# A change to a kernel

A Trainium2 kernel in Tile. Each change is traced through the code before it is run; then its result is given, and at the end why.

## The inputs

From the reference program:

~~~python
kernel_name = 'mk_xattn_seq_d4_seqx_r8_5ddc14'
~~~

The reference program's inputs, by name, type and shape:

~~~text
x: float32 [4, 256, 256]
ctx_2048: float32 [4, 256, 256]
mask_BxS2_bf1: bool [4, 256]
mask_BxS2_ik0: int32 [4, 256]
mask_Bx1xSxS2_ff0: float32 [4, 1, 256, 256]
L0_xattn_ln1_scale: float32 [256]
L0_xattn_ln1_offset: float32 [256]
L0_xattn_wq1: float32 [256, 2048]
L0_xattn_bq1: float32 [2048]
L0_xattn_wk1: float32 [256, 2048]
L0_xattn_bk1: float32 [2048]
L0_xattn_wv1: float32 [256, 2048]
L0_xattn_bv1: float32 [2048]
L0_xattn_wo1: float32 [2048, 256]
L0_xattn_bo1: float32 [256]
L0_xattn_bias_k1: float32 [1, 1, 16, 128]
L0_xattn_bias_v1: float32 [1, 1, 16, 128]
L0_xattn_ln2_scale: float32 [256]
L0_xattn_ln2_offset: float32 [256]
L0_xattn_wq2: float32 [256, 2048]
L0_xattn_bq2: float32 [2048]
L0_xattn_wk2: float32 [256, 2048]
L0_xattn_bk2: float32 [2048]
L0_xattn_wv2: float32 [256, 2048]
L0_xattn_bv2: float32 [2048]
L0_xattn_wo2: float32 [2048, 256]
L0_xattn_bo2: float32 [256]
L0_xattn_bias_k2: float32 [1, 1, 16, 128]
L0_xattn_bias_v2: float32 [1, 1, 16, 128]
L0_xattn_ln_mlp_scale: float32 [256]
L0_xattn_ln_mlp_offset: float32 [256]
L0_xattn_w_fc1: float32 [256, 1024]
L0_xattn_b_fc1: float32 [1024]
L0_xattn_w_fc2: float32 [1024, 256]
L0_xattn_b_fc2: float32 [256]
L1_xattn_ln1_w: float32 [256]
L1_xattn_ln1_b: float32 [256]
L1_xattn_q_w: float32 [256, 256]
L1_xattn_q_b: float32 [256]
L1_xattn_k_w: float32 [256, 256]
L1_xattn_k_b: float32 [256]
L1_xattn_v_w: float32 [256, 256]
L1_xattn_v_b: float32 [256]
L1_xattn_cproj_w: float32 [256, 256]
L1_xattn_cproj_b: float32 [256]
L1_xattn_ln2_w: float32 [256]
L1_xattn_ln2_b: float32 [256]
L1_xattn_fc_w: float32 [256, 1024]
L1_xattn_fc_b: float32 [1024]
L1_xattn_proj_w: float32 [1024, 256]
L1_xattn_proj_b: float32 [256]
L2_xattn_q_w: float32 [256, 256]
L2_xattn_q_b: float32 [256]
L2_xattn_kv_w: float32 [256, 512]
L2_xattn_kv_b: float32 [512]
L2_xattn_out_w: float32 [256, 256]
L2_xattn_out_b: float32 [256]
L2_xattn_postnorm_w: float32 [256]
L2_xattn_mlp_w1: float32 [256, 1024]
L2_xattn_mlp_b1: float32 [1024]
L2_xattn_mlp_w2: float32 [1024, 256]
L2_xattn_mlp_b2: float32 [256]
L3_xattn_Wq: float32 [256, 256]
L3_xattn_bq: float32 [256]
L3_xattn_Wk: float32 [256, 64]
L3_xattn_bk: float32 [64]
L3_xattn_Wv: float32 [256, 64]
L3_xattn_bv: float32 [64]
L3_xattn_Wo: float32 [256, 256]
L3_xattn_bo: float32 [256]
L3_xattn_gamma: float32 [256]
L3_xattn_beta: float32 [256]
~~~

## The kernel

This version passes the check below. Parts that the changes do not touch are left out, as marked.

~~~python
import math
from contextlib import ExitStack
import concourse.bass as bass
import concourse.tile as tile
from concourse import mybir
from concourse.masks import make_identity
from concourse._compat import with_exitstack
F32 = mybir.dt.float32
AF = mybir.ActivationFunctionType
ALU = mybir.AluOpType
AX = mybir.AxisListType
PSUM = bass.MemoryType.PSUM
P = 128
B, S, D = 4, 256, 256
NT = B * S // P
# ... lines 16 to 26 left out
_CS = {}
for _n, _r in _CS_PARTS:
    _CS[_n] = (sum(r for _, r in _CS_PARTS[: len(_CS)]), _r)
_CS_ROWS = sum(r for _, r in _CS_PARTS)
# ... lines 31 to 37 left out
_RB = {}
# ... lines 39 to 42 left out
def kernel_body(ctx: ExitStack, tc: tile.TileContext, a: dict, out: bass.AP):
    nc = tc.nc
    const = ctx.enter_context(tc.tile_pool(name="const", bufs=1))
    xp = ctx.enter_context(tc.tile_pool(name="xp", bufs=3))
    hp = ctx.enter_context(tc.tile_pool(name="hp", bufs=1))
    sm = ctx.enter_context(tc.tile_pool(name="sm", bufs=4))
# ... lines 49 to 71 left out
    X = xp.tile([P, NT, D], F32, tag="X", name="X0")
# ... lines 73 to 76 left out
    craw = xp.tile([P, NT, D], F32, tag="X", name="craw")
    for i in range(2):
        nc.scalar.dma_start(craw[:, 4 * i : 4 * i + 4, :], c_t[:, 4 * i : 4 * i + 4, :])
    def columns(rows, n, name):
        pt = bank("pj")
        nc.tensor.transpose(pt[:, :n], rows, ident[:n, :n])
        cols = const.tile([P, n], F32, tag=name, name=name)
# ... lines 84 to 86 left out
    for i in range(2):
        rows = sm.tile([_C0_ROWS, P], F32, tag="rows", name=f"rows{i}", bufs=2)
        nc.gpsimd.dma_start(rows, a[f"cols{i + 1}"])
        cols0.append(columns(rows, _C0_ROWS, f"cols0_{i}"))
    rows = sm.tile([_CS_ROWS + 2, P], F32, tag="rows", name="rows_s", bufs=2)
# ... lines 92 to 98 left out
    def col(name):
        at, n = _CS[name]
# ... lines 101 to 103 left out
    def row(name):
        at, n = _RB[name]
# ... lines 106 to 116 left out
    SHIFT, HIDDEN = (16, 0), (17, 1)
    def feature_major(src, dst, half, scale=None, offset=None):
# ... lines 119 to 133 left out
    def ln_stats(src, eps):
        mv = sm.tile([P, NT, 2], F32, tag="mv", name="mv")
        for tt in range(NT):
            st = sm.tile([P, nc.vector.BN_STATS_DIM], F32, tag="st", name="st")
# ... lines 138 to 143 left out
    def layer_norm_T(src, scale, offset):
        mv, rstd = ln_stats(src, eps5)
        hT = hp.tile([P, 2, NT * P], F32, tag="hT", name="hT")
        for half in range(2):
            xn = [l0.tile([P, D], F32, tag="xn", name="xn", bufs=6) for _ in range(4)]
            for i in range(4):
                tt = 4 * half + i
# ... lines 151 to 157 left out
        dst = xp.tile([P, NT, D], F32, tag="X", name=f"X_{name}")
        for tt in range(NT):
# ... lines 160 to 167 left out
    NG, HG = 4, 4
# ... lines 169 to 171 left out
    with tc.tile_pool(name="l0", bufs=2) as l0:
        for li in range(2):
            n = li + 1
            cols = cols0[li]
# ... lines 176 to 180 left out
            for hg in range(NG):
# ... lines 182 to 192 left out
                at = _C0["bias_v"] + hg * HG
# ... lines 194 to 198 left out
                for bp in range(2):
                    tok = slice(bp * 512, (bp + 1) * 512)
                    V = l0.tile([P, 4, 512], F32, tag="V", name="V")
                    for i in range(4):
                        pt = bank("pj")
                        at = (4 * bp + i) * P
                        for k in range(2):
                            nc.tensor.matmul(
                                pt, ctxT[:, k, at : at + P], wv[:, k, :], start=(k == 0), stop=(k == 1)
                            )
                        nc.vector.tensor_tensor(V[:, i, :], pt, bvb, ALU.add)
                    qT = l0.tile([P, HG, 512], F32, tag="qT", name="qT")
                    kT = l0.tile([P, HG, 2, S + 1], F32, tag="kT", name="kT")
                    for h in range(HG):
# ... lines 213 to 217 left out
                        nc.vector.tensor_scalar(
                            qT[:, h, :], pt, cols[:, _C0["bq"] + hh : _C0["bq"] + hh + 1], QS,
# ... lines 220 to 224 left out
                        nc.scalar.activation(
                            kT[:, h, :, :S], pt.rearrange("p (b s) -> p b s", b=2), AF.Identity,
                            bias=cols[:, _C0["bk"] + hh : _C0["bk"] + hh + 1],
                        )
                    for bb in range(2):
                        at = _C0["bias_k"] + hg * HG
                        nc.gpsimd.tensor_copy(kT[:, :, bb, S], cols[:, at : at + HG])
                    for bb in range(2):
                        b = 2 * bp + bb
                        E = []
                        for qt in range(2):
                            e = l0.tile([P, HG, S + 1], F32, tag="E", name="E", bufs=4)
                            nm = sm.tile([P, HG], F32, tag="nm", name="nm")
                            rs = sm.tile([P, HG], F32, tag="rs", name="rs")
                            for h in range(HG):
                                pt = bank("s")
                                at = bb * S + qt * P
                                nc.tensor.matmul(
                                    pt[:, : S + 1], qT[:, h, at : at + P], kT[:, h, bb, :],
                                    start=True, stop=True,
                                )
                                nc.vector.tensor_reduce(
                                    nm[:, h : h + 1], pt[:, : S + 1], AX.X, ALU.max, negate=True
                                )
                                nc.scalar.activation(
                                    e[:, h, :], pt[:, : S + 1], AF.Exp,
                                    bias=nm[:, h : h + 1], accum_out=rs[:, h : h + 1],
                                )
                            rinv = sm.tile([P, HG], F32, tag="rinv", name="rinv")
# ... lines 254 to 258 left out
                            E.append(e)
                        cT = l0.tile([P, HG, S], F32, tag="cT", name="cT")
                        for h in range(HG):
                            pt = bank("et")
                            for kc in range(2):
                                for qt in range(2):
                                    nc.tensor.transpose(
                                        pt[:, kc * S + qt * P : kc * S + (qt + 1) * P],
                                        E[qt][:, h, kc * P : (kc + 1) * P], ident,
                                    )
                            eT = l0.tile([P, 2, S], F32, tag="eT", name="eT", bufs=3)
                            evac(eT.rearrange("p k q -> p (k q)"), pt)
                            pt = bank("o")
                            for kc in range(2):
                                nc.tensor.matmul(
                                    pt[:, :S], V[:, 2 * bb + kc, h * P : (h + 1) * P], eT[:, kc, :],
                                    start=(kc == 0), stop=(kc == 1),
                                )
                            evac_plus(
                                cT[:, h, :], pt[:, :S],
                                cols[:, _C0["bias_v"] + hg * HG + h : _C0["bias_v"] + hg * HG + h + 1],
                            )
                        pt = bank("o")
                        for qt in range(2):
                            q = slice(qt * P, (qt + 1) * P)
                            for h in range(HG):
                                nc.tensor.matmul(
                                    pt[:, qt * D : (qt + 1) * D], cT[:, h, q], wo[:, h, :],
# ... lines 287 to 290 left out
            X = Xn
    late = ctx.enter_context(tc.tile_pool(name="late", bufs=1))
    def late_tile(shape, tag, dtype=F32):
        return late.tile(shape, dtype, tag=tag, name=tag)
# ... lines 295 to 300 left out
    te, ve, se, ge, dma = (Pinned(e) for e in (nc.tensor, nc.vector, nc.scalar, nc.gpsimd, nc.sync))
    def pe(out, lhsT, rhs, start, stop, **more):
        te.matmul(out, lhsT, rhs, start=start, stop=stop, **more)
    def turn(out, src):
        te.transpose(out, src, ident)
    EXP, GELU, GELU_TANH = 6, 10, 11
    class Ring:
        def __init__(self, tiles):
            self.free = [(0.0, i, t) for i, t in enumerate(tiles)]
            self.n = len(tiles)
        def when(self, n):
            return sorted(self.free)[n - 1][0] if len(self.free) >= n else None
        def take(self):
            self.free.sort()
            return self.free.pop(0)
        def give(self, item, when):
            self.free.append((when, item[1], item[2]))
    class Post:
        def __init__(self, engines, ns, run, table=None, gives=()):
            self.engines, self.us, self.run, self.table, self.gives = engines, ns / 1e3, run, table, gives
    class Task:
        def __init__(self, b, shape, us, run, after=(), takes=(), posts=(), gives=(), lag=0.0, pair=None):
            self.b, self.shape, self.us, self.run = b, shape, us, run
            self.after = [t for t in after if t is not None]
            self.takes, self.posts, self.gives = takes, posts, gives
            self.lag, self.pair = lag, pair
            self.done = self.level = None
            self.then = []
            for t in self.after:
                t.then.append(self)
            tasks.append(self)
    tasks = []
# ... lines 333 to 339 stand in the diff
            w.append(late_tile([P, 2, n], f"w{layer}{part}"))
            dma.dma_start(w[-1], a[name].rearrange("(k p) n -> p k n", p=P))
        return w
    w1 = load_w(1, *((f"L1_xattn_{k}_w", D) for k in ("q", "k", "v", "cproj")))
    mlp_w1 = late_tile([P, 2, 1024], "f1"), late_tile([P, 8, D], "f2")
    fetch_mlp(mlp_w1, "L1_xattn_fc_w", "L1_xattn_proj_w")
    w2 = load_w(2, ("L2_xattn_q_w", D), ("L2_k_w", D), ("L2_v_w", D), ("L2_xattn_out_w", D))
# ... lines 347 to 358 stand in the diff
    PLUS = ring_of(2, [P, S], "plus")
    PO = [Ring([None, None]) for _ in range(2)]
    v_holds = {}
    raws = {1: late_tile([P, S], "mraw1", mybir.dt.uint8), 2: late_tile([P, S], "mraw2", mybir.dt.int32)}
    def Xb(b):
        return X[:, 2 * b : 2 * b + 2, :]
    def copied(dst, src, n, gives=()):
        def run(e):
            ve.tensor_copy(dst(), src()) if e == "DVE" else se.copy(dst(), src())
        return Post(("DVE", "ACT"), 420 if n == 256 else 680, run, gives=gives)
    def affine(dst, src, scale, bias, gives=()):
        def run(e):
            if e == "DVE":
                if scale is not None and bias is not None:
                    ve.tensor_scalar(dst(), src(), scale, bias, ALU.mult, ALU.add)
                elif scale is not None:
                    ve.tensor_scalar(dst(), src(), scale, None, ALU.mult)
                else:
                    ve.tensor_scalar(dst(), src(), bias, None, ALU.add)
            elif bias is None:
                se.activation(dst(), src(), AF.Copy, scale=scale)
            else:
                se.activation(dst(), src(), AF.Identity, bias=bias, scale=1.0 if scale is None else scale)
        return Post(("DVE", "ACT"), 500, run, gives=gives)
    def plus_row_to(b, after, dst, name):
        def run(e):
            for i in range(2):
                ge.tensor_tensor(dst()[:, i, :], dst()[:, i, :], row(name), ALU.add)
# ... lines 387 to 394 stand in the diff
                    ve.bn_stats(s, src()[:, i, :])
                    ve.bn_aggr(mv[:, i, :], s)
                else:
                    ve.tensor_tensor_reduce(
                        st["xn"]()[:, i, :], src()[:, i, :], src()[:, i, :], 1.0, 0.0, ALU.mult, ALU.add,
                        accum_out=mv[:, i, 1:2],
                    )
            if mean:
                ve.tensor_scalar(v, mv[:, :, 1], eps, None, ALU.add)
# ... lines 404 to 415 stand in the diff
            ve.tensor_tensor(r, r, h, ALU.mult)
            st["apply"](mv, r)
        def normal(mv, r):
            for i in range(2):
                to = st["xn"]()[:, i, :]
                if mean:
                    ve.tensor_scalar(to, src()[:, i, :], mv[:, i, 0:1], r[:, i : i + 1], ALU.subtract, ALU.mult)
                else:
                    ve.tensor_scalar(to, src()[:, i, :], r[:, i : i + 1], None, ALU.mult)
        st.setdefault("apply", normal)
        t = Task(b, None, 0, None, after, takes=take, posts=[Post(("DVE",), 1100, stats)])
        t = Task(b, None, 0, None, [t], posts=[Post(("ACT",), 450, root, EXP)])
        return Task(b, None, 0, None, [t], posts=[Post(("DVE",), 1200, apply)])
    def transposed(b, after, src, st, scale=None, offset=None, gives=()):
        u = {}
        def run():
            pt = u["pt"][2]
            for fc in range(2):
                for i in range(2):
                    turn(pt[:, fc * S + i * P : fc * S + (i + 1) * P], src()[:, i, fc * P : (fc + 1) * P])
        posts = []
        for fc in range(2):
# ... lines 438 to 441 left out
            give = [(PS, u, "pt")] if fc else []
            if scale is None:
                posts.append(copied(dst, part, 256, give))
            else:
                posts.append(
                    affine(dst, part, scale[:, fc : fc + 1], offset[:, fc : fc + 1] if offset is not None else None, give)
                )
        return Task(b, "full", 0.45, run, after, takes=[(PS, u, "pt"), (HTs, st, "hT")], posts=posts, gives=gives)
    shift_tiles = [[], []]
    for i in range(4):
        t = late_tile([P, 2, P], f"shift{i}")
        nc.gpsimd.memset(t, 0.0)
        nc.gpsimd.memset(t.rearrange("p a (s c) -> p a s c", c=32)[:, :, :, HIDDEN[i % 2]], -1.0)
        shift_tiles[i % 2].append(t)
    SHIFTS = [Ring(t) for t in shift_tiles]
    class Layer:
        def __init__(self, key, w, bq, bk, bv, scale, sources, given):
# ... lines 459 to 463 left out
            self.NCK = self.NK // P
            self.sel = sel8 if key == 3 else sel16
            nh = self.nh
            self.selq = late_tile([P, nh], f"selq{key}")
            nc.gpsimd.tensor_scalar(self.selq, self.sel, scale, None, ALU.mult)
            self.bqx = late_tile([P, 2, nh], f"bqx{key}")
            self.bkx = bk if key == 3 else late_tile([P, 2, 2], f"bkx{key}")
# ... lines 471 to 478 left out
            if key != 3:
# ... lines 480 to 485 left out
                raw = late_tile([P, B * S // P], f"hraw{key}", dtype=dtype)
                with nc.allow_non_contiguous_dma(reason="a mask, once"):
                    nc.gpsimd.dma_start(raw, mask.rearrange("o (c p) -> p (o c)", p=P))
                self.hide = late_tile([P, B * S // P], f"hide{key}")
                nc.gpsimd.tensor_scalar(self.hide, raw, 0.0, HIDE, ALU.is_equal, ALU.mult)
    def attention(L, b, after, hTs, dst, dst_after, weights_at):
        key, hd, nh, NK, NCK = L.key, L.hd, L.nh, L.NK, L.NCK
        st = {}
        n = D // hd if key != 3 else 8
# ... lines 495 to 498 left out
        if key == 3:
            def fetch(e):
                dma.dma_start(st["m"][2], L.given[b, 0].rearrange("(c p) s -> p c s", p=P))
            masks = Task(b, None, 0, None, after, takes=[(M3, st, "m")], posts=[Post(("SP",), 100, fetch)], lag=4.0)
        else:
            def fetch(e):
                ge.dma_start(raws[key], L.given[0][:, b * S : (b + 1) * S].to_broadcast([P, S]))
            def hidden(e):
                ge.tensor_scalar(st["hide_r"][2], raws[key], 0.0, HIDE, ALU.is_equal, ALU.mult)
            t = Task(b, None, 0, None, after, takes=[(HIDES, st, "hide_r")], posts=[Post(("POOL",), 700, fetch)], lag=3.0)
            masks = Task(b, None, 0, None, [t], posts=[Post(("POOL",), 1000, hidden)])
        def queries(t, after, q):
# ... lines 511 to 514 left out
            posts = [
                affine(
                    lambda g=g: q["qm"]()[:, g, :], lambda: u["pt"][2][:, :S], L.selq[:, g : g + 1],
                    L.bqx[:, t, g : g + 1], [(PS, u, "pt")] if g == nh - 1 else [],
# ... lines 519 to 521 left out
            takes = [(PS, u, "pt"), (QK, q, "qk")] + ([(OT, st, "oT")] if t == 0 else [])
            return Task(b, "full", 0.86, run, after, takes=takes, posts=posts)
        def keys(t, after, q, give):
# ... lines 525 to 532 left out
            gives = [(PS, u, "pt")]
            if key == 3:
                posts = [affine(lambda: q["kx"](), lambda: u["pt"][2][:, :S], None, L.bkx[:, t : t + 1], gives)]
                return Task(b, "full", 0.86, run, after, takes=[(PS, u, "pt")], posts=posts)
            pl, posts, ready = {}, [], []
            for g in range(2):
                def plus(e, g=g):
                    ge.tensor_scalar(
# ... lines 541 to 547 left out
                last = t == 1 and g == 1
                ready.append(
                    Task(
                        b, None, 0, None, [masks], takes=[(PLUS, pl, g)], posts=[Post(("POOL",), 560, plus)],
                        gives=[(HIDES, st, "hide_r")] if last else [],
                    )
                )
                posts.append(Post(("DVE",), 480, add, gives=[(PLUS, pl, g)] + (gives if key == 1 and g else [])))
                if key == 2:
                    posts.append(
                        affine(
                            lambda g=g: q["kx"]()[:, g, S:], lambda: u["pt"][2][:, S : 2 * S], sel16[:, g : g + 1],
                            L.bkx[:, t, g : g + 1], gives if g else [],
                        )
                    )
            return Task(
                b, "full", 0.86 * len(L.sources), run, after + ready, takes=[(PS, u, "pt")], posts=posts, gives=give
            )
        def values(si, after, give):
            u = {}
            def fill(e):
                V = st[f"V{si}"][2]
                if v_holds.get(st[f"V{si}"][1]) == (key == 3):
                    return
                v_holds[st[f"V{si}"][1]] = key == 3
                ge.memset(V, 0.0 if key == 3 else 1.0)
                if key == 3:
                    ge.memset(V[:, :, 16 : 16 + 32 * n].rearrange("p j (v c) -> p j v c", c=32)[:, :, :, 8:16], 1.0)
# ... lines 576 to 582 left out
            def add(e, j):
                ve.tensor_tensor(
                    st[f"V{si}"][2][:, j, 16 : 16 + 32 * n].rearrange("p (v c) -> p v c", c=32)[:, :, :hd],
# ... lines 586 to 588 left out
            t = Task(b, None, 0, None, after, takes=[(VV, st, f"V{si}")], posts=[Post(("POOL",), 600, fill)])
            posts = [
                Post(("DVE",), 430, lambda e, j=j: add(e, j), gives=[(PS, u, "pt")] if j else []) for j in range(2)
            ]
            us = 1.73 if key != 3 else 0.6
            return Task(b, "full", us, run, [t], takes=[(PS, u, "pt")], posts=posts, gives=give)
        qs, ks = [], []
        for t in range(2):
            q = {"shift": {}}
            q["qm"] = lambda q=q: q["qk"][2][:, : nh * S].rearrange("p (g s) -> p g s", g=nh)
            if key == 3:
                q["kx"] = lambda q=q: q["qk"][2][:, nh * S : nh * S + S]
            else:
                q["kx"] = lambda q=q: q["qk"][2][:, nh * S : nh * S + 2 * NK].rearrange("p (g s) -> p g s", g=2)
            qs.append(q)
        from_hT = []
        ready = []
        for t in range(2):
            tq = queries(t, after, qs[t])
            tk = keys(t, [tq], qs[t], [])
            from_hT += [tq, tk]
            ready.append([tq, tk])
        vs = [values(si, after, []) for si in range(len(L.sources))]
        from_hT += vs
        Task(b, None, 0, None, from_hT, gives=[(HTs, hTs, "hT")])
        def ending(u, t, V_task):
            w = {}
            def turns():
# ... lines 617 to 620 left out
            def quotients(e):
                pt, xo = w["pt"][2], w["xo"][2]
                rs = sm.tile([P, 2, 2, 8], F32, tag="rs3", name="rs3")
                for r in range(2):
# ... lines 625 to 634 left out
                    else:
                        m = pt.rearrange("p (a r s c) -> p a r s c", a=2, r=2, c=32)[:, :, r, :, :]
                        ve.reciprocal(rs[:, :, r, :4], m[:, :, :, 16 * (1 - r)])
                        ve.tensor_tensor(
                            xo.rearrange("p a (s r d) -> p a r s d", r=2, d=16)[:, :, r],
                            m[:, :, :, 16 * r : 16 * r + 16],
                            rs[:, :, r, :4].rearrange("p a (s o) -> p a s o", o=1).to_broadcast([P, 2, 4, 16]),
                            ALU.mult,
# ... lines 643 to 649 stand in the diff
                    turn(w["p2"][2][:, qt * P : (qt + 1) * P], w["xo"][2][:, qt, :])
            return Task(
                b, "full", 0.25, back, [t1], takes=[(PS, w, "p2")], gives=[(XO, w, "xo")],
                posts=[copied(lambda: st["oT"][2][:, t, :], lambda: w["p2"][2][:, :S], 256, [(PS, w, "p2")])],
            )
        def saved(u):
            return copied(
                lambda: u["c"][2].rearrange("p r q -> p (r q)"), lambda: u["po"][2], 512,
                [(PS, u, "po"), (PO[key == 3], u, "pm")],
            )
        def unit8(t, q):
# ... lines 661 to 667 stand in the diff
                        for qt in range(2):
                            for i in range(2):
                                r = slice(64 * pair + 32 * i, 64 * pair + 32 * i + 32)
                                pe(
                                    v[i][2][:, qt * S : (qt + 1) * S],
                                    q["qm"]()[r, j, qt * P : (qt + 1) * P], q["kx"]()[r, :], True, True,
# ... lines 674 to 698 stand in the diff
                                to = v["eq", i][2][:, qt, :]
                                se.activation(to, to, AF.Exp, bias=v["nm", i][:, qt : qt + 1], scale=-1.0)
                        def turns(i=i, v=v):
                            for kc in range(2):
                                for qt in range(2):
                                    turn(
                                        v["t", i][2][:, kc * S + qt * P : kc * S + (qt + 1) * P],
                                        v["eq", i][2][:, qt, kc * P : (kc + 1) * P],
                                    )
                        tx = Task(b, None, 0, None, [ts], posts=[Post(("ACT",), 1000, exps, EXP)])
# ... lines 709 to 718 stand in the diff
                                gives=[(EQ, v, ("eq", i))],
                            )
                        )
                def weighted(j=j):
                    r, j2 = divmod(j, 2)
                    for kc in range(2):
                        for s in range(4):
# ... lines 726 to 739 stand in the diff
        def unit16(t, q):
            u = {"e": {}}
            per = 512 // NK
# ... lines 743 to 748 stand in the diff
                        def maxima(g=g, q0=q0, pair=pair, v=v):
                            for a in range(per):
                                for i in range(2):
                                    r = slice(64 * pair + 32 * i, 64 * pair + 32 * i + 32)
                                    pe(
                                        v[i][2][:, a * NK : (a + 1) * NK],
                                        q["qm"]()[r, g, (q0 + a) * P : (q0 + a + 1) * P], q["kx"]()[r, g, :], True, True,
                                    )
                                yield
                        def most(e, i, g=g, q0=q0, pair=pair, v=v):
                            rows = q["shift"][g][2].rearrange("p a (s c) -> p a s c", c=32)[:, :, :, SHIFT[g]]
                            ve.tensor_reduce(
# ... lines 761 to 771 stand in the diff
                                ],
                            )
                        )
                v = {}
                def turns(g=g, v=v):
                    for qt in range(2):
                        turn(v["pt"][2][:, qt * P : (qt + 1) * P], q["shift"][g][2][:, qt, :])
                def shift(e, g=g, v=v):
                    ve.tensor_tensor(q["qx"][2][:, g, :], q["qm"]()[:, g, :], v["pt"][2][:, :S], ALU.add)
# ... lines 781 to 793 stand in the diff
                        for g in range(2):
                            for i in range(2):
                                r = slice(64 * pair + 32 * i, 64 * pair + 32 * i + 32)
                                pe(
                                    v[i][2][:, g * S : (g + 1) * S], q["kx"]()[r, g, kc * P : (kc + 1) * P],
                                    q["qx"][2][r, g, :], True, True,
                                )
                            yield
# ... lines 802 to 820 stand in the diff
                    for g in range(2):
                        for s in range(4):
# ... lines 823 to 838 stand in the diff
            return ending(u, t, V_tasks[-1])
        ends = [(unit8 if key == 3 else unit16)(t, qs[t]) for t in range(2)]
        w = {}
        def project():
            for qt in range(2):
                for k in range(2):
                    pe(
                        w["pt"][2][:, qt * D : (qt + 1) * D], st["oT"][2][:, k, qt * P : (qt + 1) * P], L.w[3][:, k, :],
# ... lines 847 to 850 left out
            ve.tensor_tensor(to, w["pt"][2].rearrange("p (i d) -> p i d", i=2), base, ALU.add)
        return Task(
            b, "full", 1.73, project, ends + dst_after, takes=[(PS, w, "pt")] + weights_at,
            posts=[Post(("DVE",), 690, add, gives=[(PS, w, "pt")])], gives=[(OT, st, "oT")],
        )
    layers = {
        1: Layer(
            1, w1, col("L1_xattn_q_b"), col("L1_xattn_k_b"), row("L1_xattn_v_b"), 0.25, [ctxT],
# ... lines 859 to 869 left out
    def mlp(b, kind, after, st):
        f, b1, table, func, out_row, scale, offset = {
            0: (mlp_w0, col("L0_xattn_b_fc1"), GELU, AF.Gelu, "L0_xattn_b_fc2",
                col("L0_xattn_ln_mlp_scale"), col("L0_xattn_ln_mlp_offset")),
            1: (mlp_w1, col("L1_xattn_fc_b"), GELU_TANH, AF.Gelu_apprx_tanh, "L1_xattn_proj_b",
                col("L1_xattn_ln2_w"), col("L1_xattn_ln2_b")),
            2: (mlp_w2, col("L2_xattn_mlp_b1"), GELU_TANH, AF.Gelu_apprx_tanh, "L2_xattn_mlp_b2",
                col("L2_xattn_postnorm_w"), None),
        }[kind]
# ... lines 879 to 885 stand in the diff
        ups = []
        for half in range(2):
            u = {}
            def up(half=half, u=u):
                for j in range(4):
# ... lines 891 to 896 left out
            def act(e, j, half=half, u=u):
                m = 4 * half + j
                se.activation(
                    st["fT"][2][:, m, :], u[j // 2][2][:, j % 2 * S : (j % 2 + 1) * S], func, bias=b1[:, m : m + 1]
                )
            ups.append(
                Task(
                    b, "full", 3.45, up, [tt] + ups, takes=[(PS, u, 0), (PS, u, 1)],
                    posts=[
                        Post(
                            ("ACT",), 475, lambda e, j=j, act=act: act(e, j), table,
                            [(PS, u, j // 2)] if j % 2 else [],
# ... lines 909 to 911 left out
                    gives=[(HTs, st, "hT")] if half else [],
# ... lines 913 to 916 left out
        for i in range(2):
            u = {}
            def down(i=i, u=u):
                for m in range(8):
                    pe(u["pt"][2][:, :D], st["fT"][2][:, m, i * P : (i + 1) * P], f[1][:, m, :], m == 0, m == 7)
            def add(e, i=i, u=u):
                to = Xb(b)[:, i, :]
                ve.tensor_tensor(to, u["pt"][2][:, :D], to, ALU.add)
            downs.append(
# ... lines 926 to 932 stand in the diff
    out_t = out.rearrange("b (c p) d -> p b c d", p=P)
    def closing(b, after):
        st = {"xn": None}
        def apply(mv, r):
            for i in range(2):
                y = Xb(b)[:, i, :]
                ve.scalar_tensor_tensor(y, y, mv[:, i, 0:1], row("L3_xattn_gamma"), ALU.subtract, ALU.mult)
                ve.scalar_tensor_tensor(y, y, r[:, i : i + 1], row("L3_xattn_beta"), ALU.mult, ALU.add)
                dma.dma_start(out_t[:, b, i, :], y)
        st["apply"] = apply
        norm(b, after, lambda: Xb(b), 1e-6, True, st)
    mlp_w2 = []
    def fetch_w2(e):
# ... lines 946 to 961 stand in the diff
    tw2 = Task(0, None, 0, None, [t for d in at0 for t in d], posts=[Post(("SP",), 100, fetch_w2)], lag=12.0)
    for b in range(B):
        st = {}
        st["xn"] = lambda st=st: st["x"][2]
        tn = norm(b, at0[b], lambda b=b: Xb(b), 1e-5, True, st, [(EQ, st, "x")])
        tp = plus_row_to(b, [tn], lambda b=b: Xb(b), "L1_xattn_cproj_b")
        tt = transposed(
# ... lines 969 to 982 stand in the diff
        st = {}
        tt = transposed(b, m2, lambda b=b: Xb(b), st)
        tp = plus_row_to(b, [tt], lambda b=b: Xb(b), "L3_xattn_bo")
        to = attention(layers[3], b, [tt, tw3], st, lambda b=b: (Xb(b), Xb(b)), [tp], [])
        closing(b, [to])
    for t in reversed(tasks):
        t.level = t.us + sum(p.us for p in t.posts) + t.lag + 0.25 + max((n.level for n in t.then), default=0.0)
    clock = {"PE": 0.0, "DVE": 0.0, "ACT": 0.0, "POOL": 0.0, "SP": 0.0}
    table, shape, held = None, None, False
    TURN, LATE, NEAR, SOLO, TABLE, STAGGER = 0.2, 0.2, 0.06, 0.45, 2.66, 40.0
    todo = set(tasks)
    order = {t: i for i, t in enumerate(tasks)}
    count = {t: len(t.after) for t in tasks}
    open_ = [t for t in tasks if not t.after]
    def rank(t):
        return t.level - STAGGER * t.b
    def earliest(t):
        when = max([d.done + NEAR for d in t.after], default=0.0)
        need = {}
        for r, _, _ in t.takes:
# ... lines 1003 to 1008 left out
        if held and any(p.table not in (None, table) for p in t.posts):
            return None
        return when
    def emit(group, start):
        nonlocal table, shape, held
        for t in group:
            for r, h, k in t.takes:
                h[k] = r.take()
        end = start
        if group[0].shape:
            end = start + max(t.us for t in group)
            clock["PE"], shape = end, group[0].shape
            if group[0].shape == "rows":
# ... lines 1022 to 1028 left out
            end += LATE
        queue = [(t, p) for t in group for p in t.posts]
        queue.sort(key=lambda tp: tp[0].posts.index(tp[1]))
        for t in group:
            t.done = end
        for t, p in queue:
            def ends(e):
                more = TABLE if e == "ACT" and p.table not in (None, table) else 0.0
                return max(clock[e], end) + more + p.us
# ... lines 1038 to 1044 left out
            clock[e] = done
            p.run(e)
            t.done = max(t.done, done)
            for r, h, k in p.gives:
                r.give(h[k], done)
        for t in group:
            t.done += t.lag
            for r, h, k in t.gives:
                r.give(h[k], max(clock["PE"], t.done if not t.shape else 0.0))
            held = getattr(t, "holds", held) if hasattr(t, "holds") else held
            open_.remove(t)
            for n in t.then:
                count[n] -= 1
                if not count[n]:
                    open_.append(n)
    while open_:
        found = [(t, earliest(t)) for t in open_]
        found = [(t, w) for t, w in found if w is not None]
        assert found, [(t.b, t.shape, t.level) for t in open_]
        best = None
        products = []
        for t, w in found:
            if not t.shape:
                continue
            start = max(w, clock["PE"] + (TURN if t.shape != shape else 0.0))
            cost = start + (TABLE / 2 if any(p.table not in (None, table) for p in t.posts) else 0.0)
            if t.shape != "rows":
                products.append((cost, start, [t]))
                continue
            for o, v in found:
                if o.shape != "rows" or o.pair == t.pair or (o.pair < t.pair):
                    continue
                need = {}
                for r, _, _ in (*t.takes, *o.takes):
                    need[r] = need.get(r, 0) + 1
                when = [r.when(n) for r, n in need.items()]
                if None in when:
                    continue
                both = max([start, v, *when])
                more = TABLE / 2 if any(p.table not in (None, table) for p in o.posts) else 0.0
                products.append((both + max(more, cost - start), both, [t, o]))
# ... lines 1086 to 1094 stand in the diff
        else:
            emit(best[2], best[1])
_DIRECT = [
    "L0_xattn_wq1", "L0_xattn_wk1", "L0_xattn_wv1", "L0_xattn_wo1",
    "L0_xattn_wq2", "L0_xattn_wk2", "L0_xattn_wv2", "L0_xattn_wo2",
    "L0_xattn_w_fc1", "L0_xattn_w_fc2",
# ... lines 1101 to 1103 left out
    "L3_xattn_Wq", "L3_xattn_Wk", "L3_xattn_Wv", "L3_xattn_Wo", "L3_xattn_bk",
]
def kernel(**inputs):
# ... lines 1107 to 1122 left out
    for i in (1, 2):
        parts = [f"bq{i}", f"bk{i}", f"bias_k{i}", f"bias_v{i}", f"ln{i}_scale", f"ln{i}_offset"]
        given[f"cols{i}"] = _np.concatenate([v[f"L0_xattn_{p}"].reshape(-1, 128) for p in parts])
# ... lines 1126 to 1130 left out
    for name, x in given.items():
        x = _np.ascontiguousarray(x)
        arrays[f"in_{name}_dram"] = x
        aps[name] = nc.dram_tensor(
            f"in_{name}_dram", x.shape, _mybir.dt.from_np(x.dtype), kind="ExternalInput"
        ).ap()
    o = nc.dram_tensor("out_0_dram", (B, S, D), F32, kind="ExternalOutput").ap()
# ... lines 1138 to 1141 left out
~~~

## The check

Each version is built for the chip and then run in the instruction-level simulator with its race detector on. The run must end, and the outputs must be finite and agree with the reference within bounds. A version can fail by a data race, a semaphore race, a deadlock, NaN or inf, wrong values, a read of memory that it has not written, or a refusal by the build. The simulator fills memory that was never written with NaN and refuses most reads of bytes that still belong to an earlier tile. Tile gives a tile its slot at its first write; tiles of one tag take their slots in the order in which the code first writes them, while other ready work may be reordered; a deadlock over slots is found when the kernel is built.

## Change 1, to the kernel above

~~~diff
--- before.py
+++ after.py
@@ -333,7 +333,6 @@
     PS = Ring([bank(t) for t in ("pj", "s", "et", "o") for _ in range(2)])
     HT = hp.tile([P, 4, 2, S], F32, tag="hT", name="HT")
     HTs = Ring([HT[:, i] for i in range(4)])
-    FT = Ring([xp.tile([P, 8, S], F32, tag="X", name=f"fT{i}") for i in range(2)])
     def load_w(layer, *names):
         w = []
         for part, (name, n) in zip("qkvo", names):
@@ -347,12 +346,12 @@
     def ring_of(n, shape, tag):
         return Ring([late_tile(shape, f"{tag}{i}") for i in range(n)])
     QK = ring_of(4, [P, 1536], "qk")
-    VV = ring_of(4, [P, 2, 16 * 32 + 16], "V")
-    EE = ring_of(3, [P, 4, 2, S], "e")
-    QX = ring_of(3, [P, 2, S], "qx")
-    EQ = ring_of(4, [P, 2, S], "eq")
+    VV = ring_of(3, [P, 2, 16 * 32 + 16], "V")
+    EE = Ring(
+        [late_tile([P, 8, S], f"e{i}") for i in range(3)] + [xp.tile([P, 8, S], F32, tag="X", name=f"e{i}") for i in (3, 4)]
+    )
+    EQ = ring_of(8, [P, 2, S], "eq")
     OT = ring_of(3, [P, 2, S], "oT")
-    CC = ring_of(1, [P, 2, S], "c")
     XO = ring_of(1, [P, 2, P], "xo")
     M3 = ring_of(2, [P, 2, S], "m3")
     HIDES = ring_of(1, [P, S], "hide_r")
@@ -387,8 +386,10 @@
         return Task(b, None, 0, None, after, posts=[Post(("POOL",), 1450, run)])
     def norm(b, after, src, eps, mean, st, take=()):
         def stats(e):
-            mv = st["mv"] = sm.tile([P, 2, 2], F32, tag="mv2", name="mv2")
-            v = st["v"] = sm.tile([P, 2], F32, tag="iv", name="iv")
+            all_ = sm.tile([P, 8], F32, tag="mv8", name="mv8", bufs=8)
+            mv = st["mv"] = all_[:, 0:4].rearrange("p (i c) -> p i c", i=2)
+            v = st["v"] = all_[:, 4:6]
+            st["r"] = all_[:, 6:8]
             for i in range(2):
                 if mean:
                     s = sm.tile([P, nc.vector.BN_STATS_DIM], F32, tag="st", name="st")
@@ -404,12 +405,12 @@
             else:
                 ve.tensor_scalar(v, mv[:, :, 1], 1.0 / D, eps, ALU.mult, ALU.add)
         def root(e):
-            r = st["r"] = sm.tile([P, 2], F32, tag="ir", name="ir")
+            r = st["r"]
             se.activation(r, st["v"], AF.Ln)
             se.activation(r, r, AF.Exp, scale=-0.5)
         def apply(e):
             v, r, mv = st["v"], st["r"], st["mv"]
-            h = sm.tile([P, 2], F32, tag="ih", name="ih")
+            h = sm.tile([P, 2], F32, tag="ih", name="ih", bufs=2)
             ve.tensor_tensor(h, v, r, ALU.mult)
             ve.tensor_tensor(h, h, r, ALU.mult)
             ve.tensor_scalar(h, h, -0.5, 1.5, ALU.mult, ALU.add)
@@ -643,7 +644,7 @@
                         )
             t1 = Task(
                 b, "full", 0.5, turns, [V_task], takes=[(PS, w, "pt"), (XO, w, "xo")],
-                posts=[Post(("DVE",), 900, quotients, gives=[(PS, w, "pt")])], gives=[(CC, u, "c")],
+                posts=[Post(("DVE",), 900, quotients, gives=[(PS, w, "pt")])], gives=[(EQ, u, "c")],
             )
             def back():
                 for qt in range(2):
@@ -661,7 +662,11 @@
             u = {}
             S_tasks, V_tasks = [], []
             for j in range(4):
-                turned = []
+                turned, Ss = [], []
+                grab = Task(
+                    b, None, 0, None, S_tasks or ready[t] + [masks],
+                    takes=[(EE, u, j)] + ([(PO[1], u, "pm"), (PS, u, "po")] if j == 0 else []),
+                )
                 for pair in range(2):
                     v = {}
                     def scores(j=j, pair=pair, v=v):
@@ -674,25 +679,21 @@
                                 )
                             yield
                     def least(e, i, v=v):
-                        v["nm", i] = sm.tile([P, 2], F32, tag="nm3", name="nm3", bufs=6)
+                        v["nm", i] = sm.tile([P, 2], F32, tag="nm3", name="nm3", bufs=10)
                         for qt in range(2):
                             ve.tensor_tensor_reduce(
                                 v["eq", i][2][:, qt, :], v[i][2][:, qt * S : (qt + 1) * S], st["m"][2][:, qt, :],
                                 -1.0, BIG, ALU.add, ALU.min, accum_out=v["nm", i][:, qt : qt + 1],
                             )
-                    last = t == 1 and j == 3 and pair == 1
                     takes = [(PS, v, 0), (PS, v, 1), (EQ, v, ("eq", 0)), (EQ, v, ("eq", 1))]
-                    if j == 0 and pair == 0:
-                        takes += [(PO[1], u, "pm"), (PS, u, "po")]
                     ts = Task(
-                        b, "rows", 0.9, scores, ready[t] + [masks] + S_tasks[-1:], takes=takes, pair=pair,
+                        b, "rows", 0.9, scores, [grab], takes=takes, pair=pair,
                         posts=[
                             Post(("DVE",), 980, lambda e, i=i, least=least: least(e, i), gives=[(PS, v, i)])
                             for i in range(2)
                         ],
-                        gives=([(QK, q, "qk")] if j == 3 and pair == 1 else []) + ([(M3, st, "m")] if last else []),
-                    )
-                    S_tasks.append(ts)
+                    )
+                    Ss.append(ts)
                     for i in range(2):
                         def exps(e, i=i, v=v):
                             for qt in range(2):
@@ -709,10 +710,10 @@
                         s = 2 * pair + i
                         turned.append(
                             Task(
-                                b, "full", 0.48, turns, [tx] + turned[:1], takes=[(PS, v, ("t", i))] + ([(EE, u, j)] if not turned else []),
+                                b, "full", 0.48, turns, [tx], takes=[(PS, v, ("t", i))],
                                 posts=[
                                     copied(
-                                        lambda j=j, s=s: u[j][2][:, s, :, :].rearrange("p k q -> p (k q)"),
+                                        lambda j=j, s=s: u[j][2][:, 2 * s : 2 * s + 2, :].rearrange("p k q -> p (k q)"),
                                         lambda i=i, v=v: v["t", i][2], 512, [(PS, v, ("t", i))],
                                     )
                                 ],
@@ -726,14 +727,16 @@
                             at = 16 + 32 * (4 * t + s) - 16 * j2
                             pe(
                                 u["po"][2][32 * s : 32 * s + 32, r * S : (r + 1) * S],
-                                st["V0"][2][:, kc, at : at + 32], u[j][2][:, s, kc, :],
+                                st["V0"][2][:, kc, at : at + 32], u[j][2][:, 2 * s + kc, :],
                                 j == 0 and kc == 0, j2 == 1 and kc == 1, skip_group_check=True,
                             )
+                S_tasks = Ss
                 V_tasks.append(
                     Task(
-                        b, "cols", 0.86, weighted, turned + vs + V_tasks[-1:], takes=[(CC, u, "c")] if j == 3 else [],
+                        b, "cols", 0.86, weighted, turned + vs + V_tasks[-1:], takes=[(EQ, u, "c")] if j == 3 else [],
                         posts=[saved(u)] if j == 3 else [],
-                        gives=[(EE, u, j)] + ([(VV, st, "V0")] if t == 1 and j == 3 else []),
+                        gives=[(EE, u, j)] + ([(QK, q, "qk")] if j == 3 else [])
+                        + ([(M3, st, "m"), (VV, st, "V0")] if t == 1 and j == 3 else []),
                     )
                 )
             return ending(u, t, V_tasks[-1])
@@ -743,6 +746,7 @@
             shifted = []
             for g in range(2):
                 Ms = []
+                grab = Task(b, None, 0, None, ready[t], takes=[(SHIFTS[g], q["shift"], g)])
                 for q0 in range(0, 2, per):
                     for pair in range(2):
                         v = {}
@@ -761,11 +765,10 @@
                                 rows[:, q0 : q0 + per, 2 * pair + i], v[i][2].rearrange("p (a k) -> p a k", a=per),
                                 AX.X, ALU.max, negate=True,
                             )
-                        first = not Ms
                         Ms.append(
                             Task(
-                                b, "rows", 0.9, maxima, ready[t] + Ms[:1], pair=pair,
-                                takes=[(PS, v, 0), (PS, v, 1)] + ([(SHIFTS[g], q["shift"], g)] if first else []),
+                                b, "rows", 0.9, maxima, [grab], pair=pair,
+                                takes=[(PS, v, 0), (PS, v, 1)],
                                 posts=[
                                     Post(("DVE",), 690, lambda e, i=i, most=most: most(e, i), gives=[(PS, v, i)])
                                     for i in range(2)
@@ -781,13 +784,17 @@
                 shifted.append(
                     Task(
                         b, "full", 0.25, turns, Ms + shifted[-1:],
-                        takes=[(PS, v, "pt")] + ([(QX, q, "qx")] if g == 0 else []),
+                        takes=[(PS, v, "pt")] + ([(EQ, q, "qx")] if g == 0 else []),
                         posts=[Post(("DVE",), 430, shift, gives=[(PS, v, "pt")])], gives=[(SHIFTS[g], q["shift"], g)],
                     )
                 )
             V_tasks = []
             for kc in range(NCK):
                 Ws = []
+                grab = Task(
+                    b, None, 0, None, shifted,
+                    takes=[(EE, u["e"], kc)] + ([(PO[0], u, "pm"), (PS, u, "po")] if kc == 0 else []),
+                )
                 for pair in range(2):
                     v = {}
                     def weights(kc=kc, pair=pair, v=v):
@@ -802,19 +809,15 @@
                     def exps(e, i, kc=kc, pair=pair, v=v):
                         bias = L.hide[:, 2 * b + kc : 2 * b + kc + 1] if kc < 2 else 0.0
                         se.activation(
-                            u["e"][kc][2][:, 2 * pair + i, :, :].rearrange("p g q -> p (g q)"), v[i][2], AF.Exp, bias=bias
+                            u["e"][kc][2][:, 4 * pair + 2 * i : 4 * pair + 2 * i + 2, :].rearrange("p g q -> p (g q)"), v[i][2], AF.Exp, bias=bias
                         )
-                    end = kc == NCK - 1 and pair == 1
                     Ws.append(
                         Task(
-                            b, "rows", 0.9, weights, shifted + Ws, pair=pair,
-                            takes=[(PS, v, 0), (PS, v, 1)] + ([(EE, u["e"], kc)] if pair == 0 else [])
-                            + ([(PO[0], u, "pm"), (PS, u, "po")] if kc == 0 and pair == 0 else []),
+                            b, "rows", 0.9, weights, [grab], pair=pair, takes=[(PS, v, 0), (PS, v, 1)],
                             posts=[
                                 Post(("ACT",), 660, lambda e, i=i, exps=exps: exps(e, i), EXP, gives=[(PS, v, i)])
                                 for i in range(2)
                             ],
-                            gives=[(QX, q, "qx"), (QK, q, "qk")] if end else [],
                         )
                     )
                 def weighted(kc=kc):
@@ -823,16 +826,16 @@
                             at = 16 + 32 * (8 * t + 2 * s + g) - 16 * g
                             pe(
                                 u["po"][2][32 * s : 32 * s + 32, g * S : (g + 1) * S],
-                                st[f"V{kc // 2}"][2][:, kc % 2, at : at + 32], u["e"][kc][2][:, s, g, :],
+                                st[f"V{kc // 2}"][2][:, kc % 2, at : at + 32], u["e"][kc][2][:, 2 * s + g, :],
                                 kc == 0 and g == 0, kc == NCK - 1, skip_group_check=True,
                             )
                 last = kc == NCK - 1
                 V_tasks.append(
                     Task(
                         b, "cols", 0.86, weighted, Ws + [vs[kc // 2]] + V_tasks[-1:],
-                        takes=[(CC, u, "c")] if last else [],
+                        takes=[(EQ, u, "c")] if last else [],
                         posts=[saved(u)] if last else [],
-                        gives=[(EE, u["e"], kc)]
+                        gives=[(EE, u["e"], kc)] + ([(EQ, q, "qx"), (QK, q, "qk")] if last else [])
                         + ([(VV, st, f"V{kc // 2}")] if t == 1 and kc % 2 == 1 else []),
                     )
                 )
@@ -879,7 +882,7 @@
         st["xn"] = lambda: st["fT"][2][:, 0:2, :]
         src = (lambda: Xb(b)) if kind < 2 else (lambda: st["fT"][2][:, 2:4, :])
         tn = norm(
-            b, after, src, 1e-5 if kind < 2 else 1e-6, kind < 2, st, [(FT, st, "fT")] if kind < 2 else []
+            b, after, src, 1e-5 if kind < 2 else 1e-6, kind < 2, st, [(EE, st, "fT")] if kind < 2 else []
         )
         tp = plus_row_to(b, [tn], lambda: Xb(b), out_row)
         tt = transposed(b, [tn], st["xn"], st, scale, offset)
@@ -926,7 +929,7 @@
                 Task(
                     b, "full", 3.45, down, [ups[-1], tp] + downs, takes=[(PS, u, "pt")],
                     posts=[Post(("DVE",), 430, add, gives=[(PS, u, "pt")])],
-                    gives=[(FT, st, "fT")] if i else [],
+                    gives=[(EE, st, "fT")] if i else [],
                 )
             )
         return downs
@@ -946,16 +949,12 @@
         mlp_w2.extend([mw.tile([P, 2, 1024], F32, tag="f1", name="f1"), mw.tile([P, 8, D], F32, tag="f2", name="f2")])
         for t, n in zip(mlp_w2, ("L2_xattn_mlp_w1", "L2_xattn_mlp_w2")):
             dma.dma_start(t, a[n].rearrange("(k p) n -> p k n", p=P))
-    w3k = late_tile([P, 2, 8, 4, 8], "w3k")
-    def fetch_w3(e):
-        w3 = [w1[0], w1[1][:, :, :64], w1[2][:, :, :64], w1[3]]
-        for t, n in zip(w3, ("Wq", "Wk", "Wv", "Wo")):
-            dma.dma_start(t, a[f"L3_xattn_{n}"].rearrange("(k p) n -> p k n", p=P))
-        layers[3].w = [w3[0], w3k.rearrange("p k v g d -> p k (v g d)"), w3[2], w3[3]]
+    w3k = late_tile([P, 2, 8, 4, 8], "w3heads")
+    w3 = load_w(3, ("L3_xattn_Wq", D), ("L3_xattn_Wk", 64), ("L3_xattn_Wv", 64), ("L3_xattn_Wo", D))
     def spread_w3(e):
         for k in range(2):
             for g in range(4):
-                ge.tensor_copy(w3k[:, k, :, g, :], w1[1][:, k, :64].rearrange("p (v d) -> p v d", d=8))
+                ge.tensor_copy(w3k[:, k, :, g, :], w3[1][:, k, :].rearrange("p (v d) -> p v d", d=8))
     at0, at1 = [], []
     for b in range(B):
         at0.append(mlp(b, 0, [], {}))
@@ -969,14 +968,14 @@
             b, [tn], st["xn"], st, col("L1_xattn_ln1_w"), col("L1_xattn_ln1_b"), gives=[(EQ, st, "x")]
         )
         at1.append(attention(layers[1], b, [tt], st, lambda b=b: (Xb(b), Xb(b)), [tp], []))
-    tw3 = Task(0, None, 0, None, at1, posts=[Post(("SP",), 100, fetch_w3)], lag=5.0)
-    tw3 = Task(0, None, 0, None, [tw3], posts=[Post(("POOL",), 2000, spread_w3)])
+    layers[3].w = [w3[0], w3k.rearrange("p k v g d -> p k (v g d)"), w3[2], w3[3]]
+    tw3 = Task(0, None, 0, None, at0[0], posts=[Post(("POOL",), 2000, spread_w3)])
     for b in range(B):
         m1 = mlp(b, 1, [at1[b]], {})
         st, s2 = {}, {}
         tt = transposed(b, m1, lambda b=b: Xb(b), st)
         to = attention(
-            layers[2], b, [tt], st, lambda b=b, s2=s2: (Xb(b), s2["fT"][2][:, 2:4, :]), m1, [(FT, s2, "fT")]
+            layers[2], b, [tt], st, lambda b=b, s2=s2: (Xb(b), s2["fT"][2][:, 2:4, :]), m1, [(EE, s2, "fT")]
         )
         ty = plus_row_to(b, [to], lambda s2=s2: s2["fT"][2][:, 2:4, :], "L2_xattn_out_b")
         m2 = mlp(b, 2, [ty, tw2], s2)
@@ -1086,9 +1085,9 @@
             products.append((cost + SOLO, start, [t]))
         if products:
             least = min(p[0] for p in products)
-            close = [p for p in products if p[0] <= least + 0.15]
+            close = [p for p in products if p[0] <= least + 0.25]
             best = max(close, key=lambda p: (max(rank(t) for t in p[2]), -p[0]))
-        others = [(w, -rank(t), order[t], t) for t, w in found if not t.shape]
+        others = [(max(w, clock["PE"]), -rank(t), order[t], t) for t, w in found if not t.shape]
         if others and (best is None or min(others)[0] <= best[1]):
             w, _, _, t = min(others)
             emit([t], max(w, 0.0))
~~~

### Trace

**Step 1. The diff in order.**
- `FT` goes; its two `xp` tag "X" tiles become `e3`, `e4` of `EE`, five items shaped `[P, 8, S]`.
- `VV` 4 to 3, `EQ` 4 to 8; `QX` and `CC` go, and their users take `EQ`.
- `norm`: `mv`, `v`, `r` become columns 0:4, 4:6, 6:8 of one `mv8` tile (bufs 8); `ih` gets 2 bufs.
- `unit8` and `unit16`: tasks named `grab` take `EE`, `PO`, `PS`, `SHIFTS`; pair chains go; `QK`, `M3`, `qx` are given by the last V task; `nm3` 6 to 10.
- `e` is indexed by `2 * s + kc` or `2 * s + g`.
- `mlp` and the layer 2 projection take `EE` for `fT`.
- Layer 3 weights get their own tiles; `spread_w3` waits on `at0[0]`.
- The scheduler's window and the time of `others` change.

**Step 2. Shapes and space.** An `X` tile is `NT * D` = 8 x 256 floats, 8192 bytes per partition; `[P, 8, S]` is the same, so the tag does not grow. The tag has 3 buffers: the final `X` keeps one, `e3` and `e4` take the two `FT` had. Byte changes: `VV` -4224, `QX` -6144, `CC` -2048, `EQ` +8192, `w3q` and `w3o` +4096, `w3k` and `w3v` +1024: +896. In `sm`, with 32-byte slots, `mv8` is 256 against 384, `ih` -64, `nm3` +128: -64. Net is about +832 bytes. The total cannot be formed from the printed lines; the growth is small.

**Step 3. Names.** `load_w(3, ...)` makes tags `w3q`, `w3k`, `w3v`, `w3o`. Does `w3k` collide with the spread tile? That tile is now tagged "w3heads", so all tags differ. The DMAs are written before any scheduled task. `spread_w3` reads `w3[1][:, k, :]`, 64 columns split 8 by 8, after its DMA, and writes SBUF from SBUF on GpSimd, which is legal. `layers[3].w` is set while tasks are being built, before `attention(layers[3], ...)`, which waits on `tw3`. Old `w1` is no longer overwritten.

**Step 4. Indices of `e`.** `unit16`: pair 0, i 0 writes rows 0:2; pair 0, i 1 writes 2:4; pair 1, i 1 writes 6:8. Each is 512 wide, matching `v[i][2]`. The reader's `2 * s + g` with s = 2*pair + i picks 4*pair + 2*i + g. `unit8`: s = 3 writes 6:8 and reads 6 and 7. All eight rows are written before `weighted`, which waits on `Ws` or on `turned`. `fT[:, m, :]`, m 0..7, fits every ring item, and `[:, 2:4, :]` is unchanged. `c` and `qx` use `[P, 2, S]`, the shape of an `EQ` item.

**Step 5. Norm.** `stats` writes `mv` and `v`, `root` writes `r` on ScalarE, `apply` rewrites `r` on VectorE. Columns are disjoint, and the code slices then rearranges elsewhere as well. With `mean` false only column 1 of `mv` is written and only column 1 read. Can a ninth `mv8` be written before the first is finished with? Each batch's norms are chained through its layers and there are four batches, so at most four are live of 8. `ih` lives inside one `apply`, so two buffers serve.

**Step 6. `nm3`.** A tile lives from `least` to `exps`. Its companion `("eq", i)` lives at least that long, and `EQ` has 8 items, so at most 8 are live of 10. No slot cycle arises there.

**Step 7. Early gives.** Can an item be given while a reader is not yet emitted? `qx` and `QK` go at the last V task, which follows every V task and so every `Ws` of the unit. In `unit8` the j = 3 V task follows all `turned`, hence all scores. `M3` is given at t = 1, j = 3 without an edge to the t = 0 unit. The earlier version gave it at the t = 1 last scores task, also without one; the new point is later in that unit. `V0` is given at the same place as before. Both need t = 0 to keep its lead: `order[t]` breaks equal ranks in favour of the earlier-created t = 0 tasks. This is a dependence on the schedule, not a proof.

**Step 8. Row pairs.** Without the chains, pair 0 and pair 1 of one unit can run together. Pair 0 uses partitions 0:64, pair 1 uses 64:128. The PSUM page of the Trainium skill says two row tiles may not write one bank at once; here each `v[i]` is its own `PS` item, and the group sums `need` over both tasks, so four banks are taken. `maxima` writes columns `2 * pair + i`, disjoint in the shift tile.

**Step 9. PSUM accumulation in `po`.** `start` stays `j == 0 and kc == 0` in `unit8` and `kc == 0 and g == 0` in `unit16`. V tasks stay chained by `V_tasks[-1:]`, so the order of the flags is unchanged.

**Step 10. Ring starvation.** `assert found` fails if every open task lacks an item. `EE` is now shared by mlps, both unit kinds and the layer 2 projection. In `unit16` the grabs for kc 1..3 need `EE` alone, while kc 0 also needs `PO[0]` and `PS`. Could the later ones take all five? In layer 1 `NCK` is 2 and `QK` admits four units, so such early grabs hold at most four. In layer 2 two units could hold five between them if kc 0 were blocked for both. `PS` taken by ordinary tasks returns in the same `emit`, so it is not empty; it can only be late. With `max(w, clock["PE"])` ready grabs tie on time and rank decides; kc 0, with the longest chain behind it, comes first. When `PO[0]` is out, its two holders usually rank ahead.

**Step 11. Other rings.** `EQ`: `qx` is bounded by the four `QK`; batches still holding `x` have not reached layer 1 attention. Four `qx` occupy at least two batches, so at most two `x`: six of eight. An `eq` is returned after exp and a transpose that need `PS` alone, since `EE` is already held. `VV`: a layer 2 batch takes two of three, and rank prefers the earlier batch for both. A `unit8` can hold four `EE` before its V exists, the tightest mixed case; one `EE` remains for the holders of `VV`. The printed lines do not decide that schedule.

**Step 12. Weighing.** Shapes, indices, names, lifetimes and bank use all close. The riskiest new access is the shared `EE` item taken by `grab`; reuse closes with `gives=[(EE, u["e"], kc)]`, which follows the last reader. What remains possible is a stall in the scheduler, or t = 1 overtaking t = 0; neither is shown to happen. The forecast is that the version will pass.

Verdict before the run: it passes the check (chance of passing: 69 in 100).

### Result

The version passed the check.

## Why change 1 passed

A near version deadlocked:

~~~text
DeadlockException: Deadlock detected!
Tile w3k_4725 (needed by I-4949, InstTensorCopy from kernel.py::300) is waiting for a slot of tag 'w3k' (without tag= or offset=, a tile's tag is its name) of pool 'late' (bufs=1); all of that tag's slots are held by w3k_4728.
If the tiles on a line above must be live at the same time, raise bufs= for their tag or give some of them another tag.
  line 1135, in kernel: with _tile.TileContext(nc) as tc:
~~~

From that version to this one:

~~~diff
--- before.py
+++ after.py
@@ -387,6 +387,8 @@
     def norm(b, after, src, eps, mean, st, take=()):
         def stats(e):
-            mv = st["mv"] = sm.tile([P, 2, 2], F32, tag="mv2", name="mv2")
-            v = st["v"] = sm.tile([P, 2], F32, tag="iv", name="iv")
+            all_ = sm.tile([P, 8], F32, tag="mv8", name="mv8", bufs=8)
+            mv = st["mv"] = all_[:, 0:4].rearrange("p (i c) -> p i c", i=2)
+            v = st["v"] = all_[:, 4:6]
+            st["r"] = all_[:, 6:8]
             for i in range(2):
                 if mean:
@@ -404,10 +406,10 @@
                 ve.tensor_scalar(v, mv[:, :, 1], 1.0 / D, eps, ALU.mult, ALU.add)
         def root(e):
-            r = st["r"] = sm.tile([P, 2], F32, tag="ir", name="ir")
+            r = st["r"]
             se.activation(r, st["v"], AF.Ln)
             se.activation(r, r, AF.Exp, scale=-0.5)
         def apply(e):
             v, r, mv = st["v"], st["r"], st["mv"]
-            h = sm.tile([P, 2], F32, tag="ih", name="ih")
+            h = sm.tile([P, 2], F32, tag="ih", name="ih", bufs=2)
             ve.tensor_tensor(h, v, r, ALU.mult)
             ve.tensor_tensor(h, h, r, ALU.mult)
@@ -678,5 +680,5 @@
                             yield
                     def least(e, i, v=v):
-                        v["nm", i] = sm.tile([P, 2], F32, tag="nm3", name="nm3", bufs=6)
+                        v["nm", i] = sm.tile([P, 2], F32, tag="nm3", name="nm3", bufs=10)
                         for qt in range(2):
                             ve.tensor_tensor_reduce(
@@ -948,5 +950,5 @@
         for t, n in zip(mlp_w2, ("L2_xattn_mlp_w1", "L2_xattn_mlp_w2")):
             dma.dma_start(t, a[n].rearrange("(k p) n -> p k n", p=P))
-    w3k = late_tile([P, 2, 8, 4, 8], "w3k")
+    w3k = late_tile([P, 2, 8, 4, 8], "w3heads")
     w3 = load_w(3, ("L3_xattn_Wq", D), ("L3_xattn_Wk", 64), ("L3_xattn_Wv", 64), ("L3_xattn_Wo", D))
     def spread_w3(e):
~~~

The near version broke at the tag of the layer 3 key weights. `late_tile` uses its argument as the tag in pool `late`, which has `bufs=1`, and `load_w` builds its tags as `f"w{layer}{part}"`. The call `load_w(3, ...)` therefore makes a tile tagged `w3k`. This version keeps the spread tile off that slot with `late_tile([P, 2, 8, 4, 8], "w3heads")`.

The near version wrote `"w3k"` there. Its message says `w3k_4725`, needed by `I-4949`, an `InstTensorCopy`, waits for the slot held by `w3k_4728`. Tile gives a slot at the first write, so the tile filled by DMA in `load_w` took it, although its number is higher. The spread tile is made before `load_w(3, ...)` runs, so it has the lower number, and the only printed line that writes it is the copy in `spread_w3`, which reads `w3[1][:, k, :]`: the destination needs the slot of its own source, and the source cannot be released before it is read. Two tiles that must be live together need two slots; that rule comes from the message and the `bufs=1` line.

The `mv8`, `ih` and `nm3` changes also separate the two versions. The message names none of them, and a version with only the new tag is not run.

On a chip. No chip run of this version is shown, and a pass in the simulator leaves that open.

The trace in hindsight. The forecast was right. Step 3 decided it: it asked whether `w3k` collides with the spread tile and closed it with "w3heads".

Step 7 is false in "`order[t]` breaks equal ranks": `order[t]` stands only in `others`, the tasks without a shape; scores and V tasks are chosen by rank and `-p[0]`.

Step 8 names the wrong function: `most`, not `maxima`, writes columns `2 * pair + i` of the shift tile; `maxima` only issues the matmuls into `v[i]`. The columns are disjoint all the same.

Step 11 is false in "one `EE` remains": `PO[1]` has two tokens, so two `unit8` may run, each with up to four grabs, and together can hold all five.

The layer 1 `NCK` in step 10 rests on left-out lines. The pass settles the starvation doubts of steps 10 and 11 and the `V0` lead of step 7 for this one schedule, by result and not by proof. The space total also fitted.

To carry over. When a change loads more weights through a helper that builds tags from layer and part, expand every generated tag and compare it with hand-written tags in the same `bufs=1` pool, above all where one tile is copied into the other.
